# A change to a kernel

A Trainium2 kernel in raw Bass. Each change is traced through the code before it is run; then its result is given, and at the end why.

## The kernel

This version passes the check below. Parts that the changes do not touch are left out, as marked.

~~~python
import concourse.bass as bass
from concourse import mybir
from contextlib import ExitStack, contextmanager
F32 = mybir.dt.float32
BF16 = mybir.dt.bfloat16
I32 = mybir.dt.int32
ALU = mybir.AluOpType
ACT = mybir.ActivationFunctionType
AX = mybir.AxisListType
P = 128
B, L, D = 8, 512, 128
T = L // P
NT = B * T
H, HD = 16, 8
# ... lines 15 to 19 left out
HH = H // 2
VW = 32
class Chain:
    def __init__(self, eng, sem, base=0):
        self.eng, self.sem, self.base, self.n = eng, sem, base, 0
    def add(self, ins):
        ins.then_inc(self.sem, 1)
# ... lines 27 to 32 stand in the diff
            return own.enter_context(nc.sbuf_tensor(name, shape, dt))
        def ps(name, shape, dt=F32):
            return own.enter_context(nc.psum_tensor(name, shape, dt))
        def sem(name):
            return nc.alloc_semaphore(name)
        E = A["gW"].shape[1]
# ... lines 39 to 41 left out
        xn_t = sb("xn_t", [P, 2, T, D], F32)
# ... lines 43 to 49 stand in the diff
        wqk = sb("wqk", [P, 2, D], F32)
# ... lines 51 to 61 left out
        x_in = [sem(f"x_in{u}") for u in range(2)]
# ... lines 63 to 69 stand in the diff
        vg_kept = sem("vg_kept")
        qk_out = [sem(f"qk_out{u}") for u in range(2)]
        x_d = A["x"].rearrange("b (t p) d -> b p t d", p=P)
        block = own.enter_context(nc.Block())
        @block.sync
        def _(sp):
# ... lines 76 to 89 left out
            def store_qk(i, u):
                b = i * 2 + u
                sp.wait_ge(part3, b + 1)
                for n, dst in ((0, R["q_dram"]), (1, R["k_dram"])):
                    sp.dma_start(dst[bass.ds(b, 1)].rearrange("o c p t -> (o p) c t"), qk_p[:, u, n]).then_inc(qk_out[u], 16)
            load_x(0, 0, True)
            load_x(0, 1, True)
            with sp.Fori(1, B // 2) as i:
# ... lines 98 to 111 stand in the diff
            nc.gpsimd.affine_select(out=ident[:], in_=ident[:], compare_op=ALU.not_equal, fill=1.0, base=0,
                                    pattern=[[-1, P]], channel_multiplier=1).then_inc(ident_set, 1)
            for n, stacks in enumerate((R["qs"], R["ks"])):
                nc.gpsimd.memset(stacks[:].bitcast(F32), 0.0).then_inc(stacks_zero, 1)
# ... lines 116 to 126 left out
                    nc.gpsimd.tensor_tensor(R["acc"][:, rows, :], x_t[:, u], xn_t[:, u], ALU.add).then_inc(kept, 1)
                    nc.gpsimd.tensor_copy(R["xn"][:, rows, :], xn_t[:, u]).then_inc(kept, 1)
                    pool.wait_ge(T_kept, b + 1)
                    nc.gpsimd.tensor_copy(R["xnT"][:, bass.ds(b * L, L)], xT_t[:, u]).then_inc(kept, 1)
# ... lines 131 to 205 left out
                        last = nc.tensor.transpose(p_T[:, t * P:(t + 1) * P], xn_t[:, u, t], R["ident"][:])
# ... lines 207 to 217 left out
def attention(nc, ctx, A, R):
    with ExitStack() as own:
        def sb(name, shape, dt):
            return own.enter_context(nc.sbuf_tensor(name, shape, dt))
        def ps(name, shape, dt=F32):
            return own.enter_context(nc.psum_tensor(name, shape, dt))
        def sem(name):
            return nc.alloc_semaphore(name)
# ... lines 226 to 231 left out
        at = sb("at", [P, 2, H, T, HD], F32)
# ... lines 233 to 249 left out
        b_dve_r = sem("b_dve_r")
# ... lines 251 to 257 stand in the diff
        LOADS = 2 * len(ROW_RUNS) * 16
        q_v = R["q_dram"].rearrange("b c (p h) t -> b c p (h t)", p=HD)
        k_v = R["k_dram"].rearrange("b c (p h) t -> b c p (h t)", p=HD)
        block = own.enter_context(nc.Block())
        @block.sync
        def _(sp):
# ... lines 264 to 283 left out
            for u in range(2):
# ... lines 285 to 290 stand in the diff
                sp.wait_ge(at_done, b * 4 + 4)
# ... lines 292 to 295 left out
            def batch(b, u, first=False, maxima=True, stacks=True):
                for hf in range(2):
                    if stacks:
                        sp.wait_ge(pv_done, b * UNITS + (hf + 1) * (UNITS // 2))
                        stack(b + 2, u, hf)
                    if maxima:
                        place_max(b + 1, 1 - u, hf, b * 2 + 3 + hf)
                reshape_out(b, u, first)
            for u in range(2):
                batch(u, u, first=True)
            with sp.Fori(1, B // 2 - 1) as i:
                for u in range(2):
# ... lines 308 to 313 stand in the diff
            nc.gpsimd.tensor_copy(R["identb"][:], R["ident"][:]).then_inc(identb_set, 1)
# ... lines 315 to 320 left out
            def batch(b, u, more):
                rows = bass.ds(b * T, T)
                pool.wait_ge(at_in, b * 16 + 16)
                nc.gpsimd.tensor_tensor(R["acc"][:, rows, :], R["acc"][:, rows, :], att[:, u], ALU.add).then_inc(added, 1)
                if more:
                    place_v(b + 2, u)
# ... lines 327 to 337 stand in the diff
                h, t = n // T, n % T
# ... lines 339 to 379 left out
                    last = nc.tensor.transpose(p_m[:, t * P:(t + 1) * P], os_t[:, t::T], R["ident"][:])
# ... lines 381 to 425 left out
        def _(act):
            def batch(b, first):
                for w in range(UNITS):
                    for x in range(2):
                        act.wait_ge(st_done, b * (2 * UNITS) + 2 * w + x + 1)
                        if x == 0 and not (first and w < 2):
                            act.wait_ge(pv_done, b * UNITS + w - 1)
                        nc.scalar.activation(pr[:, w % 2, 2 * x:2 * x + 2], p_st[:, x], ACT.Exp).then_inc(exp_done, 1)
            batch(0, True)
            with act.Fori(1, B) as b:
                batch(b, False)
# ... lines 437 to 519 left out
def route(nc, ctx, R, tag, w, E, K, TILES):
    gate, slot, chosen, owner = R[tag + "gate"], R[tag + "slot"], R[tag + "chosen"], R[tag + "owner"]
    with ExitStack() as own:
        def sb(name, shape, dt=F32):
            return own.enter_context(nc.sbuf_tensor(tag + name, shape, dt))
        def sem(name):
            return nc.alloc_semaphore(tag + name)
        e_no = sb("e_no", [P, NT, E])
        t_rows = sb("t_rows", [P, E, NT])
        tile_no = sb("tile_no", [P, TILES, E])
# ... lines 530 to 535 left out
        pick = sb("pick", [P, K, NT, E])
# ... lines 537 to 541 left out
        tiles = sb("tiles", [P, E])
        cum = sb("cum", [P, E])
        base = sb("base", [P, E])
# ... lines 545 to 551 stand in the diff
        tables, chain, picked_set, counted = sem("tables"), sem("chain"), sem("picked_set"), sem("counted")
        block = own.enter_context(nc.Block())
# ... lines 554 to 566 left out
        def _(pe):
            pe.wait_ge(tables, 7)
            pe.wait_ge(picked_set, 1)
            nc.tensor.matmul(p_rank[:], below[:], picked[:], start=True, stop=True)
            nc.tensor.matmul(p_total[:], ones[:], picked[:], start=True, stop=True).then_inc(counted, 1)
        @block.vector
        def _(dve):
            steps = Chain(dve, chain)
            def step(ins):
                steps.add(ins)
                steps.settle()
# ... lines 578 to 604 left out
            step(stt(out=place[:], in0=base[:].unsqueeze(2).to_broadcast([P, E, NT]), scalar=float(P), in1=place[:],
                     op0=ALU.mult, op1=ALU.add))
            for k in range(K):
# ... lines 608 to 615 stand in the diff
        def sem(name):
            return nc.alloc_semaphore(name)
        top = own.enter_context(nc.sbuf_tensor("r_top", [P, 3, NT], F32))
        logits, weights = R["logits"], R["weights"]
        chain, shifted, expd = sem("r_chain"), sem("r_shifted"), sem("r_expd")
        block = own.enter_context(nc.Block())
# ... lines 622 to 624 left out
        def _(dve):
# ... lines 626 to 633 left out
            steps.settle()
            nc.vector.tensor_tensor(weights[:], weights[:], by_row(top[:, 2]), ALU.mult)
        @block.scalar
# ... lines 637 to 705 stand in the diff
    C1 = N1 // P
    CF = W2.shape[1] // E
    owner = R[tag + "owner"]
    GROUPS = TILES // GROUP
    with ExitStack() as own:
        def sb(name, shape, dt=F32):
            return own.enter_context(nc.sbuf_tensor(tag + name, shape, dt))
        def sem(name):
            return nc.alloc_semaphore(tag + name)
        xs = sb("xs", [P, 3, GROUP, D])
        xT = sb("xT", [P, 2, GROUP * P])
        w1 = sb("w1t", [P, GROUP, N1])
        w2 = sb("w2t", [P, 3, GROUP, CF, D])
# ... lines 719 to 727 left out
        x_turned, x_kept, w1_kept, w2_kept, h_done, sil_done, hid_done, y_done, y_kept = (
            sem(n) for n in ("x_turned", "x_kept", "w1_kept", "w2_kept", "h_done", "sil_done", "hid_done", "y_done", "y_kept"))
        t_in = table_in.rearrange("(j p) d -> p j d", p=P)
        t_out = table_out.rearrange("(j p) d -> p j d", p=P)
        block = own.enter_context(nc.Block())
        def all_groups(eng, group, lo=0, hi=GROUPS):
# ... lines 734 to 767 left out
                    last = nc.tensor.transpose(p_x[:, n * P:(n + 1) * P], xs[:, u % 3, n], R["ident"][:])
# ... lines 769 to 865 left out
def expert_biases(nc, ctx, A, R, E):
    CF, CS = A["rb1"].shape[1] // P, A["sb1"].shape[1] // P
    with ExitStack() as own:
        rows = own.enter_context(nc.sbuf_tensor("b_rows", [E * CF + CS, P], F32))
        p_b = own.enter_context(nc.psum_tensor("p_b", [P, E * CF + CS], F32))
        b_in, b_turned, w_in = (nc.alloc_semaphore(n) for n in ("b_in", "b_turned", "sw_in"))
        g_set = nc.alloc_semaphore("g_set")
        block = own.enter_context(nc.Block())
        @block.sync
        def _(sp):
            sp.dma_start(rows[0:E * CF], A["rb1"].rearrange("e (c p) -> (e c) p", p=P)).then_inc(b_in, 16)
            sp.dma_start(rows[E * CF:], A["sb1"].rearrange("o (c p) -> (o c) p", p=P)).then_inc(b_in, 16)
            sp.dma_start(R["b2"][0:E], A["rb2"]).then_inc(w_in, 16)
            sp.dma_start(R["b2"][E:E + 1], A["sb2"]).then_inc(w_in, 16)
            sp.dma_start(R["sw1"][:], A["sW1"].rearrange("o p f -> (o p) f")).then_inc(w_in, 16)
            sp.dma_start(R["sw2"][:], A["sW2"].rearrange("o (c p) d -> (o p) c d", p=P)).then_inc(w_in, 16)
            sp.wait_ge(w_in, 64)
        @block.tensor
        def _(pe):
            pe.wait_ge(b_in, 32)
            n = E * CF + CS
            nc.tensor.transpose(p_b[:], rows[:], R["ident"][0:n, 0:n]).then_inc(b_turned, 1)
        @block.vector
        def _(dve):
            nc.vector.memset(R["gates"][:, :, E], 1.0).then_inc(g_set, 1)
# ... lines 891 to 897 stand in the diff
        def sb(name, shape, dt=F32):
            return own.enter_context(nc.sbuf_tensor("s_" + name, shape, dt))
        def sem(name):
            return nc.alloc_semaphore("s_" + name)
# ... lines 902 to 906 left out
# ... lines 907 to 913 stand in the diff
# ... lines 914 to 920 left out
                    last = nc.tensor.transpose(p_g[:, t * P:(t + 1) * P], gs[:, t], R["ident"][:])
# ... lines 922 to 941 left out
        def _(act):
            def batch(b, u, first):
                for c in range(CS):
                    act.wait_ge(h_done, b * CS + c + 1)
                    if c == 0 and not first:
                        act.wait_ge(o_done, b - 1)
                    nc.scalar.activation(hs[:, u, c], p_h[:, c], ACT.Gelu, bias=R["b1T"][:, S0 + c:S0 + c + 1]).then_inc(hs_done, 1)
            for u in range(2):
                batch(u, u, True)
            with act.Fori(1, B // 2) as i:
                for u in range(2):
                    batch(i * 2 + u, u, False)
# ... lines 954 to 996 left out
NS = 16
DR = 128
def norm_and_mix(nc, ctx, A, R):
    E = A["w_router"].shape[0]
    with ExitStack() as own:
        def sb(name, shape, dt=F32):
            return own.enter_context(nc.sbuf_tensor("m_" + name, shape, dt))
        def sem(name):
            return nc.alloc_semaphore("m_" + name)
# ... lines 1006 to 1012 left out
        minus_half = sb("minus_half", [P, T])
        xc = sb("xc", [P, T, D])
        sq = sb("sq", [P, T, D])
        stat = sb("stat", [P, 2, 4, T])
        xs = sb("xs", [P, 2, T, D])
        xn_t = sb("xn_t", [P, 2, T, D])
        hn = sb("hn", [P, T, D])
# ... lines 1020 to 1025 stand in the diff
        w_in, r_turned, r_kept, wtap_set, set_up = sem("w_in"), sem("r_turned"), sem("r_kept"), sem("wtap_set"), sem("set_up")
        x_kept, chain, var_done, rstd_done, xn_done, hn_done, h_ready, added = (
            sem("x_kept"), sem("chain"), sem("var_done"), sem("rstd_done"), sem("xn_done"), sem("hn_done"), sem("h_ready"), sem("added"))
        x_turned, xT_kept, h_turned, hT_kept, g_done, g_kept, c_done, c_kept, copied = (
            sem("x_turned"), sem("xT_kept"), sem("h_turned"), sem("hT_kept"), sem("g_done"), sem("g_kept"), sem("c_done"), sem("c_kept"), sem("copied"))
        block = own.enter_context(nc.Block())
        LOADS = 16 * (6 + NC)
        @block.sync
        def _(sp):
# ... lines 1035 to 1042 left out
            sp.wait_ge(w_in, LOADS)
        @block.gpsimd
        def _(pool):
# ... lines 1046 to 1064 stand in the diff
            for k in range(TAPS):
# ... lines 1066 to 1072 stand in the diff
                def rstd(n):
# ... lines 1074 to 1081 stand in the diff
                dve.wait_ge(hn_done, b + 1)
                steps.add(nc.vector.tensor_tensor(hn[:], hn[:], nw[:, 0].unsqueeze(1).to_broadcast([P, T, D]), ALU.mult))
                steps.settle()
                nc.vector.tensor_tensor(h_t[:, u], hn[:], nw[:, 1].unsqueeze(1).to_broadcast([P, T, D]), ALU.add).then_inc(h_ready, 1)
                dve.wait_ge(g_done, b + 1)
                nc.vector.tensor_copy(R["logits2"][:, bass.ds(b * T, T), :], p_g[:]).then_inc(g_kept, 1)
# ... lines 1088 to 1096 left out
            nc.tensor.transpose(p_g[:].rearrange("p t e -> p (t e)")[:, 0:E], rrows[:], R["ident"][0:E, 0:E]).then_inc(r_turned, 1)
# ... lines 1098 to 1105 left out
                    last = nc.tensor.transpose(p_T[:, 0, t * P:(t + 1) * P], xn_t[:, u, t], R["ident"][:])
# ... lines 1107 to 1111 left out
                    last = nc.tensor.transpose(p_T[:, 1, t * P:(t + 1) * P], h_t[:, u, t], R["ident"][:])
# ... lines 1113 to 1159 left out
def step_sizes(nc, ctx, A, R):
    with ExitStack() as own:
        def sb(name, shape, dt=F32):
            return own.enter_context(nc.sbuf_tensor("d_" + name, shape, dt))
        def sem(name):
            return nc.alloc_semaphore("d_" + name)
        BC = 2 * NS
# ... lines 1167 to 1171 left out
        first = sb("first", [3 * BC, L], BF16)
# ... lines 1173 to 1175 left out
        z_pos = sb("z_pos", [P, NC, L])
        z_ln = sb("z_ln", [P, NC, L])
        p_dr = own.enter_context(nc.psum_tensor("d_p_dr", [P, L], F32))
        p_bc = own.enter_context(nc.psum_tensor("d_p_bc", [3 * BC, L], F32))
# ... lines 1180 to 1186 stand in the diff
        def _(sp):
            sp.dma_start(xpw[:], A["x_proj_w"].rearrange("(c p) n -> p c n", p=P)).then_inc(w_in, 16)
            sp.dma_start(dtw[:], A["dt_proj_w"]).then_inc(w_in, 16)
            for c in range(NC):
                sp.dma_start(dtb[:, c:c + 1], A["dt_proj_b"][c * P:(c + 1) * P].unsqueeze(1)).then_inc(w_in, 16)
        @block.gpsimd
# ... lines 1193 to 1201 stand in the diff
            pe.wait_ge(bcw_set, 1)
            def batch(b, is_first):
                tok = bass.ds(b * L, L)
# ... lines 1205 to 1222 left out
            with pe.Fori(1, B) as b:
                batch(b, False)
        @block.scalar
        def _(act):
            act.wait_ge(w_in, LOADS)
            nc.scalar.activation(R["A_neg"][:], R["A_log"][:], ACT.Exp).then_inc(a_exp, 1)
            def batch(b, is_first):
                act.wait_ge(z_done, b + 1)
                if not is_first:
                    act.wait_ge(d_done, b)
# ... lines 1233 to 1246 left out
        def _(dve):
            dve.wait_ge(a_exp, 1)
            nc.vector.tensor_scalar(R["A_neg"][:], R["A_neg"][:], -1.0, None, ALU.mult)
            def batch(b, is_first):
# ... lines 1251 to 1260 left out
                dve.wait_ge(split, b * 4 + 2)
                nc.vector.tensor_copy(first[BC:2 * BC], rest[BC:2 * BC])
                nc.vector.tensor_copy(first[2 * BC:], rest[2 * BC:]).then_inc(split, 1)
# ... lines 1264 to 1272 stand in the diff
            return own.enter_context(nc.sbuf_tensor("y_" + name, shape, dt))
# ... lines 1274 to 1280 stand in the diff
        du = sb("du", [P, 2, NC, L])
# ... lines 1282 to 1287 left out
        p_b = own.enter_context(nc.psum_tensor("y_p_b", [P, 2, L], F32))
# ... lines 1289 to 1296 stand in the diff
        LOADS = 16 * (1 + NC)
        def on_pool(n, c):
            return (n, c) != (NS - 1, 1)
# ... lines 1300 to 1308 left out
        def _(sp):
            sp.dma_start(opw[:], A["out_proj_w"].rearrange("(c p) d -> p c d", p=P)).then_inc(w_in, 16)
            for c in range(NC):
# ... lines 1312 to 1323 stand in the diff
                    pool.wait_ge(b_kept, b * NS + n + 1)
                    for c in range(NC):
                        if on_pool(n, c):
                            if not (first and n < 2):
                                pool.wait_ge(h_done, b * NS * NC + (n - 2) * NC + c + 1)
                            nc.gpsimd.tensor_tensor(dbu[:, n % 2, c], du[:, u, c], bs[:, n % 2], ALU.mult).then_inc(dbu_done, 1)
            batch(0, 0, True)
            batch(1, 1, False)
            with pool.Fori(1, B // 2) as i:
                for u in range(2):
                    batch(i * 2 + u, u, False)
# ... lines 1335 to 1341 stand in the diff
                    if n == 1:
                        pe.wait_ge(dbu_dve, b * N_DVE)
                nc.tensor.matmul(p_b[:, n % 2], pick[:, n], R["bc"][:, bass.ds(b * L, L)], start=True, stop=True).then_inc(b_done, 1)
# ... lines 1345 to 1353 left out
                    nc.tensor.matmul(p_y[:, c], R["ident"][:], hc[:, n % 2, c], start=n == 0, stop=n == NS - 1).then_inc(y_sum, 1)
# ... lines 1355 to 1388 left out
            def step(b, u):
                nc.scalar.activation(dl[:, u], R["delta"][:, :, bass.ds(b * L, L)], ACT.Copy).then_inc(dl_done, 1)
# ... lines 1391 to 1416 left out
        def _(dve):
# ... lines 1418 to 1422 left out
                nc.vector.tensor_tensor(du[:, u], R["delta"][:, :, tok], R["u"][:, :, tok], ALU.mult).then_inc(du_done, 1)
# ... lines 1424 to 1479 left out
            batch(B - 1, 1, False, after=False)
# ... lines 1481 to 1498 stand in the diff
    with ExitStack() as own:
        def sb(name, shape, dt=F32):
# ... lines 1501 to 1506 stand in the diff
        hid = sb("hid", [P, 2, CF, L])
        p_w = own.enter_context(nc.psum_tensor("v_p_w", [P, 2, CF, P], F32))
        p_h = own.enter_context(nc.psum_tensor("v_p_h", [P, 2, CF, L], F32))
# ... lines 1510 to 1521 stand in the diff
# ... lines 1522 to 1525 left out
                    last = nc.tensor.transpose(p_w[:, 0, c], raw[:, m, c], R["ident"][:])
# ... lines 1527 to 1534 left out
                        last = nc.tensor.matmul(p_h[:, m, c], wT[:, m, c], R["xnT"][:, tok], start=True, stop=True)
# ... lines 1536 to 1548 left out
            with pe.Fori(1, B // 2) as i:
                for u in range(2):
                    hidden(i * 2 + u, False)
# ... lines 1552 to 1557 stand in the diff
                    act.wait_ge(hid_done, b)
                nc.scalar.activation(sil[:], p_h[:, 0], ACT.Silu).then_inc(sil_done, 1)
            batch(0, True)
            with act.Fori(1, B) as b:
# ... lines 1562 to 1567 stand in the diff
            def batch(b, u, first):
                dve.wait_ge(up_done, b + 1)
                dve.wait_ge(sil_done, b + 1)
                if not first:
                    dve.wait_ge(o_done, b - 1)
                nc.vector.tensor_tensor(hid[:, u], sil[:], p_h[:, 1], ALU.mult).then_inc(hid_done, 1)
                dve.wait_ge(o_done, b + 1)
                rows = R["acc"][:, bass.ds(b * T, T), :]
                nc.vector.tensor_tensor(rows, rows, p_o[:, u], ALU.add).then_inc(o_added, 1)
            for u in range(2):
                batch(u, u, True)
# ... lines 1579 to 1599 stand in the diff
        block = own.enter_context(nc.Block())
        @block.sync
        def _(sp):
            sp.dma_start(out.rearrange("b (t p) d -> p (b t) d", p=P), R["acc"][:]).then_inc(stored, 16)
            sp.wait_ge(stored, 16)
@contextmanager
def signals_of_a_part(nc):
    before = nc.snapshot_sems()
# ... lines 1608 to 1610 left out
def two_layers(nc, A, out):
    E0, K0, E1 = A["gW"].shape[1], 3, A["w_router"].shape[0]
    tiles0, tiles1 = whole(most_tiles(K0 * B * L, E0)), whole(most_tiles(B * L, E1))
    CF0, CS = A["rb1"].shape[1] // P, A["sb1"].shape[1] // P
    def dram(name, shape, dt=F32):
        return nc.dram_tensor(name, shape, dt).ap()
    with ExitStack() as ctx:
        R = {}
        def keep(scope, name, shape, dt=F32, tag="sb"):
            R[name] = scope.enter_context(nc.sbuf_tensor(name + "_" + tag, shape, dt))
# ... lines 1621 to 1623 left out
        for tag, E, K, tiles in (("a", E0, K0, tiles0), ("b", E1, 1, tiles1)):
            keep(ctx, tag + "gate", [P, K, NT])
            keep(ctx, tag + "slot", [P, K, NT], I32)
            keep(ctx, tag + "chosen", [P, NT, E])
            keep(ctx, tag + "owner", [P, tiles], I32)
            R[tag + "table"] = dram(tag + "_table", [tiles * P, D])
# ... lines 1630 to 1684 stand in the diff
_INS = {
# ... lines 1686 to 1711 left out
~~~

## The check

Each version is built for the chip and then run in the instruction-level simulator with its race detector on. The run must end, and the outputs must be finite and agree with the reference within bounds. A version can fail by a data race, a semaphore race, a deadlock, NaN or inf, wrong values, a read of memory that it has not written, or a refusal by the build. The simulator fills memory that was never written with NaN and refuses most reads of bytes that still belong to an earlier tile.

## Change 1, to the kernel above

~~~diff
--- before.py
+++ after.py
@@ -27,6 +27,19 @@
         self.n += 1
     def settle(self):
         self.eng.wait_ge(self.sem, self.base + self.n)
+def scatter_rows(nc, R, tag, slot, tiles, sent):
+    for t in tiles:
+        for k in range(slot.shape[1]):
+            nc.gpsimd.indirect_dma_start(
+                out=R[tag + "table"], out_offset=bass.IndirectOffsetOnAxis(ap=slot[:, k, t:t + 1], axis=0),
+                in_=R["xn"][:, t], in_offset=None).then_inc(sent, 16)
+def gather_rows(nc, R, tag, slot, b, got, arrived):
+    K = slot.shape[1]
+    for t in range(T):
+        for k in range(K):
+            nc.gpsimd.indirect_dma_start(
+                out=got[:, t * K + k], out_offset=None, in_=R[tag + "answers"],
+                in_offset=bass.IndirectOffsetOnAxis(ap=slot[:, k, b * T + t:b * T + t + 1], axis=0)).then_inc(arrived, 16)
 def norm_and_project(nc, ctx, A, R):
     with ExitStack() as own:
         def sb(name, shape, dt):
@@ -43,7 +56,8 @@
         xT_t = sb("xT_t", [P, 2, L], F32)
         stat = sb("stat", [P, 2, 4, T], F32)
         minus_half = sb("minus_half", [P, T], F32)
-        qk_f = sb("qk_f", [P, 2, 2, L], F32)
+        zeros = sb("zeros", [P, D], F32)
+        qk_f = R["aw1"][:].rearrange("p e f -> p (e f)")[:, 0:4 * L].rearrange("p (u n t) -> p u n t", u=2, n=2)
         qk_r = sb("qk_r", [P, 2, 2, L], F32)
         qk_p = sb("qk_p", [P, 2, 2, 3, L], BF16)
         wqkv = sb("wqkv", [P, 3 * D], F32)
@@ -63,7 +77,7 @@
         xc_done, sq_done, xn_done, a_dve = sem("xc_done"), sem("sq_done"), sem("xn_done"), sem("a_dve")
         T_done, T_kept, q_done, k_done, vg_done = sem("T_done"), sem("T_kept"), sem("q_done"), sem("k_done"), sem("vg_done")
         part1, rest1, part2, part3 = sem("part1"), sem("rest1"), sem("part2"), sem("part3")
-        stacks_zero = sem("stacks_zero")
+        stacks_zero, zeros_set = sem("stacks_zero"), sem("zeros_set")
         half_set, w_turned = sem("half_set"), sem("w_turned")
         a_act, rstd_done = sem("a_act"), sem("rstd_done")
         kept = sem("kept")
@@ -98,14 +112,21 @@
                 for u in range(2):
                     load_x(i, u, False)
                     store_qk(i - 1, u)
+            sp.wait_ge(zeros_set, 1)
+            for table in (R["atable"], R["btable"]):
+                n = table.shape[0] // P
+                sp.dma_start(table.rearrange("(p a) d -> p a d", p=P),
+                             zeros[:].unsqueeze(1).to_broadcast([P, n, D])).then_inc(R["cleared"], 16)
             for u in range(2):
                 store_qk(B // 2 - 1, u)
             for u in range(2):
                 sp.wait_ge(qk_out[u], 32 * (B // 2))
+            sp.wait_ge(R["cleared"], 32)
         @block.gpsimd
         def _(pool):
             ident = R["ident"]
             nc.gpsimd.memset(minus_half[:], -0.5).then_inc(half_set, 1)
+            nc.gpsimd.memset(zeros[:], 0.0).then_inc(zeros_set, 1)
             pool.wait_ge(half_set, 1)
             nc.gpsimd.memset(ident[:], 0.0).then_inc(ident_set, 1)
             pool.wait_ge(ident_set, 1)
@@ -251,7 +272,7 @@
         b_dve, parts_done, nmT_done, nmT_kept, nm_out = (
             sem("b_dve"), sem("parts_done"), sem("nmT_done"), sem("nmT_kept"), sem("nm_out"))
         nm_in = [sem(f"nm_in{h}") for h in range(2)]
-        identb_set = sem("identb_set")
+        identb_set, scattered, loaded = sem("identb_set"), sem("scattered"), sem("aloaded")
         UNITS = 4 * T
         SCORES = H * T
         ROW_RUNS = [(0, 3), (3, 5), (5, 6)]
@@ -285,6 +306,7 @@
                 sp.dma_start(ks[SR:MR, u], ones[:].unsqueeze(1).to_broadcast([3, H, L])).then_inc(ones_in, 16)
             for h in range(2):
                 place_max(0, 0, h, 1 + h)
+            load_first(sp, R, "a", A["rW1"], loaded)
             def reshape_out(b, u, first):
                 if not first:
                     sp.wait_ge(added, b - 1)
@@ -308,6 +330,7 @@
                     batch(i * 2 + u, u)
             batch(B - 2, 0, stacks=False)
             batch(B - 1, 1, maxima=False, stacks=False)
+            sp.wait_ge(loaded, 16)
         @block.gpsimd
         def _(pool):
             nc.gpsimd.memset(ones[:], 1.0).then_inc(ones_set, 1)
@@ -327,11 +350,17 @@
             pool.wait_ge(va_zero, 2)
             place_v(0, 0)
             place_v(1, 1)
-            with pool.Fori(0, B // 2 - 1) as i:
+            cuts = [0, NT // 2, 3 * NT // 4, NT]
+            scatter_rows(nc, R, "a", R["aslot"], range(cuts[0], cuts[1]), scattered)
+            for u in range(2):
+                batch(u, u, True)
+                scatter_rows(nc, R, "a", R["aslot"], range(cuts[u + 1], cuts[u + 2]), scattered)
+            with pool.Fori(1, B // 2 - 1) as i:
                 for u in range(2):
                     batch(i * 2 + u, u, True)
             for u in range(2):
                 batch(B - 2 + u, u, False)
+            pool.wait_ge(scattered, 16 * R["aslot"].shape[1] * NT)
         @block.tensor
         def _(pe):
             def max_scores(b, u, n, first=False):
@@ -545,7 +574,6 @@
         place = sb("place", [P, E, NT])
         prod = sb("prod", [P, NT, E])
         slot_f = sb("slot_f", [P, K, NT])
-        passed = sb("passed", [P, TILES, E])
         owner_f = sb("owner_f", [P, TILES])
         p_rank = own.enter_context(nc.psum_tensor(tag + "p_rank", [P, E, NT], F32))
         p_total = own.enter_context(nc.psum_tensor(tag + "p_total", [P, E, NT], F32))
@@ -608,8 +636,8 @@
                 step(tt(prod[:], pick[:, k], place[:].rearrange("p e t -> p t e"), ALU.mult))
                 step(nc.vector.tensor_reduce(slot_f[:, k], prod[:], AX.X, ALU.add))
             step(nc.vector.tensor_copy(slot[:], slot_f[:]))
-            step(tt(passed[:], tile_no[:], cum[:].unsqueeze(1).to_broadcast([P, TILES, E]), ALU.is_ge))
-            step(nc.vector.tensor_reduce(owner_f[:], passed[:], AX.X, ALU.add))
+            step(tt(tile_no[:], tile_no[:], cum[:].unsqueeze(1).to_broadcast([P, TILES, E]), ALU.is_ge))
+            step(nc.vector.tensor_reduce(owner_f[:], tile_no[:], AX.X, ALU.add))
             step(nc.vector.tensor_scalar(owner[:], owner_f[:], float(E - 1), None, ALU.min))
 def softmax_weights(nc, ctx, R, E):
     with ExitStack() as own:
@@ -637,69 +665,20 @@
         def _(act):
             act.wait_ge(shifted, 1)
             nc.scalar.activation(weights[:], weights[:], ACT.Exp).then_inc(expd, 1)
-def scatter_rows(nc, ctx, tag, slot, rows, K, table):
-    with ExitStack() as own:
-        sent = nc.alloc_semaphore(tag + "sent")
-        block = own.enter_context(nc.Block())
-        @block.gpsimd
-        def _(pool):
-            for t in range(NT):
-                for k in range(K):
-                    nc.gpsimd.indirect_dma_start(
-                        out=table, out_offset=bass.IndirectOffsetOnAxis(ap=slot[:, k, t:t + 1], axis=0),
-                        in_=rows[:, t], in_offset=None).then_inc(sent, 16)
-            pool.wait_ge(sent, 16 * K * NT)
-def gather_rows(nc, ctx, R, tag, slot, K, table):
-    gate = R[tag + "gate"] if K > 1 else None
-    DEPTH = 4
-    with ExitStack() as own:
-        got = own.enter_context(nc.sbuf_tensor(tag + "got", [P, DEPTH, K, D], F32))
-        arrived = [nc.alloc_semaphore(tag + f"arrived{n}") for n in range(DEPTH)]
-        taken = nc.alloc_semaphore(tag + "taken")
-        block = own.enter_context(nc.Block())
-        @block.gpsimd
-        def _(pool):
-            for t in range(NT):
-                if t >= DEPTH:
-                    pool.wait_ge(taken, K * (t - DEPTH + 1))
-                for k in range(K):
-                    nc.gpsimd.indirect_dma_start(
-                        out=got[:, t % DEPTH, k], out_offset=None, in_=table,
-                        in_offset=bass.IndirectOffsetOnAxis(ap=slot[:, k, t:t + 1], axis=0)).then_inc(arrived[t % DEPTH], 16)
-        @block.vector
-        def _(dve):
-            for t in range(NT):
-                dve.wait_ge(arrived[t % DEPTH], 16 * K * (t // DEPTH + 1))
-                for k in range(K):
-                    acc, row = R["acc"][:, t], got[:, t % DEPTH, k]
-                    if k:
-                        dve.wait_ge(taken, K * t + k)
-                    if gate is None:
-                        ins = nc.vector.tensor_tensor(acc, acc, row, ALU.add)
-                    else:
-                        ins = nc.vector.scalar_tensor_tensor(out=acc, in0=row, scalar=gate[:, k, t:t + 1], in1=acc,
-                                                             op0=ALU.mult, op1=ALU.add)
-                    ins.then_inc(taken, 1)
 GROUP = 4
 def whole(tiles):
     return -(-tiles // GROUP) * GROUP
 PER_LOAD = 4
-def load_experts(sp, R, tag, w1_d, w2_d, loaded):
+def load_first(sp, R, tag, w1_d, loaded):
     sp.dma_start(R[tag + "w1"][:], w1_d.rearrange("e p f -> p e f")).then_inc(loaded, 16)
+def load_second(sp, R, tag, w2_d, loaded):
     E, C = w2_d.shape[0], w2_d.shape[1] // P
-    for lo in range(0, E, PER_LOAD):
+    starts = range(0, E, PER_LOAD)
+    for lo in starts:
         hi = min(lo + PER_LOAD, E)
         sp.dma_start(R[tag + "w2"][:, lo * C:hi * C],
                      w2_d[lo:hi].rearrange("e (c p) d -> p (e c) d", p=P)).then_inc(loaded, 16)
-def expert_loads(E):
-    return 16 + 16 * len(range(0, E, PER_LOAD))
-def load_phase(nc, R, tag, w1, w2):
-    loaded = nc.alloc_semaphore(tag + "loaded")
-    with nc.Block() as block:
-        @block.sync
-        def _(sp):
-            load_experts(sp, R, tag, w1, w2, loaded)
-            sp.wait_ge(loaded, expert_loads(w1.shape[0]))
+    return len(starts)
 def expert_tiles(nc, R, tag, TILES, E, table_in, table_out, gated):
     W1, W2 = R[tag + "w1"], R[tag + "w2"]
     N1 = W1.shape[2]
@@ -891,7 +870,7 @@
             nc.vector.tensor_tensor(R["gates"][:, :, 0:E], R["achosen"][:], R["weights"][:], ALU.mult).then_inc(g_set, 1)
             dve.wait_ge(b_turned, 1)
             nc.vector.tensor_copy(R["b1T"][:], p_b[:])
-def shared_expert(nc, ctx, R, E):
+def shared_expert(nc, ctx, A, R, E):
     CS = R["sw2"].shape[1]
     S0 = R["b1T"].shape[1] - CS
     with ExitStack() as own:
@@ -907,7 +886,12 @@
         p_o = own.enter_context(nc.psum_tensor("s_p_o", [P, 2, T, D], F32))
         h_done, hs_done, gs_done, g_turned, g_kept, o_done, o_added = (
             sem(n) for n in ("h_done", "hs_done", "gs_done", "g_turned", "g_kept", "o_done", "o_added"))
+        loaded = sem("loaded")
         block = own.enter_context(nc.Block())
+        @block.sync
+        def _(sp):
+            loads = load_second(sp, R, "a", A["rW2"], loaded)
+            sp.wait_ge(loaded, 16 * loads)
         @block.tensor
         def _(pe):
             def hidden(b, first):
@@ -1020,6 +1004,9 @@
         h_t = sb("h_t", [P, 2, T, D])
         xT_t = sb("xT_t", [P, 2, L])
         hT_t = sb("hT_t", [P, 2, TAPS - 1 + L])
+        K = R["aslot"].shape[1]
+        got = R["bw1"][:].rearrange("p e f -> p (e f)")[:, 0:2 * T * K * D].rearrange("p (u r d) -> p u r d", u=2, d=D)
+        arrived, taken = [sem(f"arrived{u}") for u in range(2)], sem("taken")
         p_T = own.enter_context(nc.psum_tensor("m_p_T", [P, 2, L], F32))
         p_g = own.enter_context(nc.psum_tensor("m_p_g", [P, T, E], F32))
         p_c = own.enter_context(nc.psum_tensor("m_p_c", [P, 4, L], F32))
@@ -1046,19 +1033,22 @@
             nc.gpsimd.memset(minus_half[:], -0.5).then_inc(set_up, 1)
             nc.gpsimd.memset(hT_t[:, :, 0:TAPS - 1], 0.0).then_inc(set_up, 1)
             pool.wait_ge(set_up, 2)
-            with pool.Fori(0, B // 2) as i:
-                for u in range(2):
-                    b = i * 2 + u
-                    rows = bass.ds(b * T, T)
-                    pool.wait_ge(var_done, b * 2 + 1)
-                    nc.gpsimd.tensor_tensor(stat[:, 0, 3], stat[:, 0, 1], minus_half[:], ALU.pow).then_inc(rstd_done, 1)
-                    pool.wait_ge(xn_done, b + 1)
-                    nc.gpsimd.tensor_copy(R["xn"][:, rows, :], xn_t[:, u]).then_inc(copied, 1)
-                    pool.wait_ge(var_done, b * 2 + 2)
-                    nc.gpsimd.tensor_tensor(stat[:, 1, 3], stat[:, 1, 1], minus_half[:], ALU.pow).then_inc(rstd_done, 1)
-                    nc.gpsimd.tensor_tensor(R["acc"][:, rows, :], xs[:, u], xn_t[:, u], ALU.add).then_inc(copied, 1)
-                    pool.wait_ge(xT_kept, b + 1)
-                    nc.gpsimd.tensor_copy(R["xnT"][:, bass.ds(b * L, L)], xT_t[:, u]).then_inc(copied, 1)
+            for b in range(2):
+                gather_rows(nc, R, "a", R["aslot"], b, got[:, b], arrived[b])
+            for b in range(B):
+                u, rows = b % 2, slice(b * T, (b + 1) * T)
+                pool.wait_ge(var_done, b * 2 + 1)
+                nc.gpsimd.tensor_tensor(stat[:, 0, 3], stat[:, 0, 1], minus_half[:], ALU.pow).then_inc(rstd_done, 1)
+                pool.wait_ge(xn_done, b + 1)
+                nc.gpsimd.tensor_copy(R["xn"][:, rows, :], xn_t[:, u]).then_inc(copied, 1)
+                pool.wait_ge(var_done, b * 2 + 2)
+                nc.gpsimd.tensor_tensor(stat[:, 1, 3], stat[:, 1, 1], minus_half[:], ALU.pow).then_inc(rstd_done, 1)
+                nc.gpsimd.tensor_tensor(R["acc"][:, rows, :], xs[:, u], xn_t[:, u], ALU.add).then_inc(copied, 1)
+                pool.wait_ge(xT_kept, b + 1)
+                nc.gpsimd.tensor_copy(R["xnT"][:, b * L:(b + 1) * L], xT_t[:, u]).then_inc(copied, 1)
+                if b + 2 < B:
+                    pool.wait_ge(taken, b + 1)
+                    gather_rows(nc, R, "a", R["aslot"], b + 2, got[:, u], arrived[u])
         @block.vector
         def _(dve):
             dve.wait_ge(w_in, LOADS)
@@ -1066,7 +1056,7 @@
                 nc.vector.tensor_tensor(wtap[:, k], inw[:, 0:DI], taps[:, :, k], ALU.mult).then_inc(wtap_set, 1)
             dve.wait_ge(r_turned, 1)
             nc.vector.tensor_copy(rT[:], p_g[:].rearrange("p t e -> p (t e)")[:, 0:E]).then_inc(r_kept, 1)
-            STEPS = 12
+            STEPS = 11 + (K - 1) * T
             def batch(i, u, first):
                 b = i * 2 + u
                 steps = Chain(dve, chain, b * STEPS)
@@ -1074,8 +1064,18 @@
                     return lambda: dve.wait_ge(rstd_done, b * 2 + n)
                 if not first:
                     dve.wait_ge(copied, b * 3 - 3)
-                steps.add(nc.vector.tensor_copy(xs[:, u], R["acc"][:, bass.ds(b * T, T), :]))
-                steps.settle()
+                dve.wait_ge(arrived[u], i * (16 * K * T) + 16 * K * T)
+                for k in range(K):
+                    if k:
+                        steps.settle()
+                    for t in range(T):
+                        last = nc.vector.scalar_tensor_tensor(
+                            out=xs[:, u, t], in0=got[:, u, t * K + k], scalar=R["agate"][:, k, bass.ds(b * T + t, 1)],
+                            in1=R["acc"][:, bass.ds(b * T + t, 1), :] if k == 0 else xs[:, u, t], op0=ALU.mult, op1=ALU.add)
+                        if k < K - 1:
+                            steps.add(last)
+                last.then_inc(taken, 1)
+                dve.wait_ge(taken, b + 1)
                 norm_chain(nc, dve, var_done, steps, xs[:, u], xc[:], sq[:], stat[:, 0], xn_t[:, u], xn_done, rstd(1))
                 dve.wait_ge(xn_done, b + 1)
                 norm_chain(nc, dve, var_done, steps, xn_t[:, u], xc[:], sq[:], stat[:, 1], hn[:], hn_done, rstd(2))
@@ -1180,7 +1180,9 @@
         p_z = own.enter_context(nc.psum_tensor("d_p_z", [P, NC, L], F32))
         w_in, bcw_set, a_exp, dr_done, dr_kept, bc_done, z_done, z_read, z_chain, ln_done, d_done = (
             sem(n) for n in ("w_in", "bcw_set", "a_exp", "dr_done", "dr_kept", "bc_done", "z_done", "z_read", "z_chain", "ln_done", "d_done"))
-        split = sem("split")
+        split, pick_set = sem("split"), sem("pick_set")
+        got = sb("got", [P, 2, T, D])
+        arrived, taken = [sem(f"arrived{u}") for u in range(2)], sem("taken")
         block = own.enter_context(nc.Block())
         LOADS = 16 * (2 + NC)
         @block.sync
@@ -1193,9 +1195,22 @@
         def _(pool):
             pool.wait_ge(w_in, LOADS)
             nc.gpsimd.tensor_copy(bcw[:], xpw[:, :, DR:].unsqueeze(2).to_broadcast([P, NC, 3, BC])).then_inc(bcw_set, 1)
-            with pool.Fori(0, B) as b:
+            for b in range(2):
+                gather_rows(nc, R, "b", R["bslot"], b, got[:, b], arrived[b])
+            pick = R["pick"]
+            nc.gpsimd.memset(pick[:], 1.0).then_inc(pick_set, 1)
+            for b in range(B):
                 pool.wait_ge(ln_done, b + 1)
-                nc.gpsimd.tensor_tensor(R["delta"][:, :, bass.ds(b * L, L)], z_pos[:], z_ln[:], ALU.add).then_inc(d_done, 1)
+                nc.gpsimd.tensor_tensor(R["delta"][:, :, b * L:(b + 1) * L], z_pos[:], z_ln[:], ALU.add).then_inc(d_done, 1)
+                if b + 2 < B:
+                    pool.wait_ge(taken, b + 1)
+                    gather_rows(nc, R, "b", R["bslot"], b + 2, got[:, b % 2], arrived[b % 2])
+                if b < 3:
+                    pool.wait_ge(pick_set, b + 1)
+                    pool.wait_ge(d_done, b + 1)
+                    part = pick[b * BC:(b + 1) * BC]
+                    nc.gpsimd.affine_select(out=part, in_=part, compare_op=ALU.is_equal, fill=0.0, base=0,
+                                            pattern=[[-1, BC], [0, P]], channel_multiplier=1).then_inc(pick_set, 1)
         @block.tensor
         def _(pe):
             pe.wait_ge(w_in, LOADS)
@@ -1264,9 +1279,18 @@
                 dve.wait_ge(split, b * 4 + 3)
                 nc.vector.tensor_copy(R["bc"][BC:2 * BC, tok], first[BC:2 * BC])
                 nc.vector.tensor_tensor(R["bc"][2 * BC:, tok], rest[2 * BC:], first[2 * BC:], ALU.subtract).then_inc(split, 1)
+            def add_experts(i, u):
+                dve.wait_ge(arrived[u], i * (16 * T) + 16 * T)
+                rows = R["acc"][:, bass.ds((i * 2 + u) * T, T), :]
+                nc.vector.tensor_tensor(rows, rows, got[:, u], ALU.add).then_inc(taken, 1)
             batch(0, True)
-            with dve.Fori(1, B) as b:
-                batch(b, False)
+            add_experts(0, 0)
+            batch(1, False)
+            add_experts(0, 1)
+            with dve.Fori(1, B // 2) as i:
+                for u in range(2):
+                    batch(i * 2 + u, False)
+                    add_experts(i, u)
 def state_space(nc, ctx, A, R):
     with ExitStack() as own:
         def sb(name, shape, dt=F32):
@@ -1274,7 +1298,7 @@
         def sem(name):
             return nc.alloc_semaphore("y_" + name)
         BC = 2 * NS
-        pick = sb("pick", [3 * BC, BC, P], BF16)
+        pick = R["pick"]
         opw = sb("opw", [P, NC, D])
         dpar = sb("dpar", [P, NC])
         dl = sb("dl", [P, 2, NC, L])
@@ -1289,8 +1313,8 @@
         p_c = own.enter_context(nc.psum_tensor("y_p_c", [P, 2, L], F32))
         p_y = own.enter_context(nc.psum_tensor("y_p_y", [P, NC, L], F32))
         p_o = own.enter_context(nc.psum_tensor("y_p_o", [P, T, D], F32))
-        (w_in, pick_set, du_done, b_done, c_done, b_kept, da_done, dbu_done, dbu_dve, h_done, hc_done, y_sum, yu, yz_done, o_done, o_added) = (
-            sem(n) for n in ("w_in", "pick_set", "du_done", "b_done", "c_done", "b_kept", "da_done", "dbu_done", "dbu_dve", "h_done",
+        (w_in, du_done, b_done, c_done, b_kept, da_done, dbu_done, dbu_dve, h_done, hc_done, y_sum, yu, yz_done, o_done, o_added) = (
+            sem(n) for n in ("w_in", "du_done", "b_done", "c_done", "b_kept", "da_done", "dbu_done", "dbu_dve", "h_done",
                              "hc_done", "y_sum", "yu", "yz_done", "o_done", "o_added"))
         dl_done = sem("dl_done")
         block = own.enter_context(nc.Block())
@@ -1312,12 +1336,6 @@
                 sp.dma_start(dpar[:, c:c + 1], A["D_param"][c * P:(c + 1) * P].unsqueeze(1)).then_inc(w_in, 16)
         @block.gpsimd
         def _(pool):
-            nc.gpsimd.memset(pick[:], 1.0).then_inc(pick_set, 1)
-            for r in range(3):
-                pool.wait_ge(pick_set, r + 1)
-                part = pick[r * BC:(r + 1) * BC]
-                nc.gpsimd.affine_select(out=part, in_=part, compare_op=ALU.is_equal, fill=0.0, base=0,
-                                        pattern=[[-1, BC], [0, P]], channel_multiplier=1).then_inc(pick_set, 1)
             def batch(b, u, first):
                 pool.wait_ge(du_done, b + 1)
                 for n in range(NS):
@@ -1335,7 +1353,6 @@
         @block.tensor
         def _(pe):
             pe.wait_ge(w_in, LOADS)
-            pe.wait_ge(pick_set, 4)
             def spread_b(b, n, first):
                 if not (first and n < 2):
                     pe.wait_ge(b_kept, b * NS + n - 1)
@@ -1481,18 +1498,6 @@
             times_c(B - 1, NS - 1, False)
             gate(B - 1, 1)
             add_out(B - 1)
-def scale_rows(nc, ctx, R):
-    with ExitStack() as own:
-        score = own.enter_context(nc.sbuf_tensor("z_score", [P, NT], F32))
-        scored = nc.alloc_semaphore("z_scored")
-        block = own.enter_context(nc.Block())
-        @block.scalar
-        def _(act):
-            nc.scalar.activation(score[:], R["bgate"][:, 0], ACT.Sigmoid).then_inc(scored, 1)
-        @block.vector
-        def _(dve):
-            dve.wait_ge(scored, 1)
-            nc.vector.tensor_tensor(R["xn"][:], R["xn"][:], score[:].unsqueeze(2).to_broadcast([P, NT, D]), ALU.mult)
 def shared_gated(nc, ctx, A, R):
     F = A["w_gate"].shape[0]
     CF = F // P
@@ -1501,6 +1506,7 @@
             return own.enter_context(nc.sbuf_tensor("v_" + name, shape, dt))
         def sem(name):
             return nc.alloc_semaphore("v_" + name)
+        score = sb("score", [P, NT])
         raw = sb("raw", [P, 3, CF, P])
         wT = sb("wT", [P, 3, CF, P])
         sil = sb("sil", [P, CF, L])
@@ -1510,12 +1516,21 @@
         p_o = own.enter_context(nc.psum_tensor("v_p_o", [P, 2, T, D], F32))
         w_in, w_turned, w_kept, gate_done, up_done, sil_done, hid_done, o_done, o_added = (
             sem(n) for n in ("w_in", "w_turned", "w_kept", "gate_done", "up_done", "sil_done", "hid_done", "o_done", "o_added"))
+        scored, scaled, scattered, loaded = sem("scored"), sem("scaled"), sem("scattered"), sem("bloaded")
         block = own.enter_context(nc.Block())
+        @block.gpsimd
+        def _(pool):
+            pool.wait_ge(scaled, 1)
+            scatter_rows(nc, R, "b", R["bslot"], range(NT), scattered)
+            pool.wait_ge(scattered, 16 * NT)
         @block.sync
         def _(sp):
             sp.dma_start(raw[:, 0], A["w_gate"].rearrange("(c p) d -> p c d", p=P)).then_inc(w_in, 16)
             sp.dma_start(raw[:, 1], A["w_up"].rearrange("(c p) d -> p c d", p=P)).then_inc(w_in, 16)
             sp.dma_start(raw[:, 2], A["w_down"].rearrange("d (c p) -> d c p", p=P)).then_inc(w_in, 16)
+            load_first(sp, R, "b", A["gate_up"], loaded)
+            loads = 1 + load_second(sp, R, "b", A["down"], loaded)
+            sp.wait_ge(loaded, 16 * loads)
         @block.tensor
         def _(pe):
             pe.wait_ge(w_in, 48)
@@ -1552,6 +1567,7 @@
                     output(i * 2 + u, u, False)
         @block.scalar
         def _(act):
+            nc.scalar.activation(score[:], R["bgate"][:, 0], ACT.Sigmoid).then_inc(scored, 1)
             def batch(b, first):
                 act.wait_ge(gate_done, b + 1)
                 if not first:
@@ -1562,6 +1578,9 @@
                 batch(b, False)
         @block.vector
         def _(dve):
+            dve.wait_ge(scored, 1)
+            nc.vector.tensor_tensor(R["xn"][:], R["xn"][:], score[:].unsqueeze(2).to_broadcast([P, NT, D]),
+                                    ALU.mult).then_inc(scaled, 1)
             for m in range(3):
                 dve.wait_ge(w_turned, m + 1)
                 nc.vector.tensor_copy(wT[:, m], p_w[:, 0]).then_inc(w_kept, 1)
@@ -1579,21 +1598,6 @@
             with dve.Fori(1, B // 2) as i:
                 for u in range(2):
                     batch(i * 2 + u, u, False)
-def clear_tables(nc, ctx, R):
-    with ExitStack() as own:
-        zeros = own.enter_context(nc.sbuf_tensor("t_zeros", [P, D], F32))
-        zeros_set, cleared = (nc.alloc_semaphore("t_" + n) for n in ("zeros_set", "cleared"))
-        block = own.enter_context(nc.Block())
-        @block.vector
-        def _(dve):
-            nc.vector.memset(zeros[:], 0.0).then_inc(zeros_set, 1)
-        @block.sync
-        def _(sp):
-            sp.wait_ge(zeros_set, 1)
-            for table in (R["atable"], R["btable"]):
-                n = table.shape[0] // P
-                sp.dma_start(table.rearrange("(p a) d -> p a d", p=P), zeros[:].unsqueeze(1).to_broadcast([P, n, D])).then_inc(cleared, 16)
-            sp.wait_ge(cleared, 32)
 def store_acc(nc, ctx, R, out):
     with ExitStack() as own:
         stored = nc.alloc_semaphore("stored")
@@ -1630,55 +1634,49 @@
             R[tag + "answers"] = dram(tag + "_answers", [tiles * P, D])
         R["q_dram"], R["k_dram"] = dram("q_parts", [B, 3, P, L], BF16), dram("k_parts", [B, 3, P, L], BF16)
         R["at_dram"], R["nm_dram"] = dram("heads_out", [2, L * D]), dram("max_rows", [2, 3 * HH, L], BF16)
-        clear_tables(nc, ctx, R)
+        R["cleared"] = nc.alloc_semaphore("cleared")
         with ExitStack() as first, signals_of_a_part(nc):
             keep(first, "xn", [P, NT, D])
             keep(first, "xnT", [P, B * L])
             keep(first, "logits", [P, NT, E0])
             keep(first, "weights", [P, NT, E0])
+            keep(first, "aw1", [P, E0, CF0 * P])
             with ExitStack() as heads:
                 keep(heads, "v", [P, NT, D])
                 keep(heads, "qs", [P, 2, H, L], BF16)
                 keep(heads, "ks", [P, 2, H, L], BF16)
                 norm_and_project(nc, ctx, A, R)
+                softmax_weights(nc, ctx, R, E0)
+                route(nc, ctx, R, "a", R["weights"][:], E0, K0, tiles0)
                 attention(nc, ctx, A, R)
+            keep(first, "aw2", [P, E0 * CF0, D])
             keep(first, "gates", [P, NT, E0 + 1])
             keep(first, "b1T", [P, E0 * CF0 + CS])
             keep(first, "b2", [E0 + 1, D])
             keep(first, "sw1", [P, CS * P])
             keep(first, "sw2", [P, CS, D])
-            keep(first, "aw1", [P, E0, CF0 * P])
-            keep(first, "aw2", [P, E0 * CF0, D])
-            softmax_weights(nc, ctx, R, E0)
-            route(nc, ctx, R, "a", R["weights"][:], E0, K0, tiles0)
-            scatter_rows(nc, ctx, "a", R["aslot"], R["xn"], K0, R["atable"])
             expert_biases(nc, ctx, A, R, E0)
-            shared_expert(nc, ctx, R, E0)
-            load_phase(nc, R, "a", A["rW1"], A["rW2"])
+            shared_expert(nc, ctx, A, R, E0)
             expert_tiles(nc, R, "a", tiles0, E0, R["atable"], R["aanswers"], False)
-            gather_rows(nc, ctx, R, "a", R["aslot"], K0, R["aanswers"])
         with ExitStack() as states:
             keep(states, "u", [P, NC, B * L])
             keep(states, "g", [P, NC, B * L])
             keep(states, "A_log", [P, NC, NS])
             keep(states, "A_neg", [P, NC, NS])
-            with ExitStack() as rows:
-                keep(rows, "xn", [P, NT, D], tag="second")
-                keep(rows, "xnT", [P, B * L], tag="second")
-                keep(rows, "logits2", [P, NT, E1])
-                norm_and_mix(nc, ctx, A, R)
-                route(nc, ctx, R, "b", R["logits2"][:], E1, 1, tiles1)
-                scale_rows(nc, ctx, R)
-                scatter_rows(nc, ctx, "b", R["bslot"], R["xn"], 1, R["btable"])
-                shared_gated(nc, ctx, A, R)
             with ExitStack() as experts:
                 keep(experts, "bw1", [P, E1, A["gate_up"].shape[2]])
                 keep(experts, "bw2", [P, E1 * A["down"].shape[1] // P, D])
-                load_phase(nc, R, "b", A["gate_up"], A["down"])
+                with ExitStack() as rows:
+                    keep(rows, "xn", [P, NT, D], tag="second")
+                    keep(rows, "xnT", [P, B * L], tag="second")
+                    keep(rows, "logits2", [P, NT, E1])
+                    norm_and_mix(nc, ctx, A, R)
+                    route(nc, ctx, R, "b", R["logits2"][:], E1, 1, tiles1)
+                    shared_gated(nc, ctx, A, R)
                 expert_tiles(nc, R, "b", tiles1, E1, R["btable"], R["banswers"], True)
-            gather_rows(nc, ctx, R, "b", R["bslot"], 1, R["banswers"])
             keep(states, "delta", [P, NC, B * L])
             keep(states, "bc", [3 * 2 * NS, B * L], BF16)
+            keep(states, "pick", [3 * 2 * NS, 2 * NS, P], BF16)
             step_sizes(nc, ctx, A, R)
             state_space(nc, ctx, A, R)
         store_acc(nc, ctx, R, out)
~~~

### Trace

1. Hunks in order.
 - New helpers `scatter_rows` and `gather_rows`: indirect DMAs on `nc.gpsimd`, +16 each.
 - `norm_and_project`: `qk_f` becomes a view of `R["aw1"]`; new `zeros` and `zeros_set`; the clearing of both tables moves here, on `R["cleared"]`.
 - `attention`: `load_first` into `aw1` (`loaded`), scatter into `atable` (`scattered`), Pool loop partly unrolled.
 - `route`: `passed` goes, `tile_no` is overwritten.
 - Old scatter, gather and load phases are removed; `load_first` and `load_second` replace them.
 - `shared_expert`: loads `aw2`.
 - `norm_and_mix`: gathers into a view of `bw1`, gate-weighted sum into `xs`, STEPS changes.
 - `step_sizes`: gathers into `got`, `add_experts`, builds `R["pick"]`; `state_space` drops its own `pick`.
 - `shared_gated`: score, scaling, scatter, loads of `bw1` and `bw2`.
 - `two_layers`: `route` "a" goes before `attention`; scopes are regrouped.

2. `qk_f`. Does anything else use those bytes? The view takes the first 4*512 = 2048 floats of `aw1`. The first load into `aw1` is in `attention`, after the block of `norm_and_project` has closed. That E0*CF0*128 reaches 2048 cannot be computed, since the input shapes are left out. `keep(first, "aw1", ...)` now stands before the call, so the name exists and is F32.

3. Clearing tables. Pool writes `zeros` with `.then_inc(zeros_set, 1)`; sp has `sp.wait_ge(zeros_set, 1)` before the two DMAs; `sp.wait_ge(R["cleared"], 32)` ends the queue. Two DMAs give 32. The first scatter into `atable` is two parts later and into `btable` much later. `cleared` is allocated before `signals_of_a_part`, so the snapshot does not drop it.

4. `softmax_weights` and `route` "a" before `attention`. They need `logits`; `norm_and_project` takes `E` from `gW`, and the line that stores `logits` is left out, but nothing in `attention`'s printed lines writes it. `weights`, `aslot`, `agate`, `achosen` and `aowner` live in `first` or `ctx`, outside `heads`. Later `expert_biases` reads `R["achosen"]` and `R["weights"]`, both still alive.

5. `route` in place. `tile_no` is input and output of one same-shape `is_ge`, element by element, followed by `steps.settle()`. The reduce reads it afterwards. The 2x port hazard concerns shifted overlap, and this is exact overlap. No later printed line reads `tile_no`.

6. `attention` on Pool. Cuts are 0, 16, 24, 32. The scatter issues 16*3 + 8*3 + 8*3 = 96 DMAs, and the final wait is 16*3*32 = 1536 = 96*16. Batches 0 and 1 are static, then `Fori(1, 3)` gives 2 to 5, then 6 and 7: eight in all, as before. Source `xn` is only read here in printed lines; `batch` writes `acc`. Pool never waits on the scatter mid-way, so the scatter adds no cycle. `loaded` gets one +16 and `sp.wait_ge(loaded, 16)` at the end.

7. `shared_expert` loads `aw2`, which is kept after `heads` closes and before `expert_biases`. `load_second` returns the number of DMAs, and 16*loads is waited for in the same block. `expert_tiles` comes next, so the removed `load_phase` wait has its replacement for both weights: `aw1` in `attention`, `aw2` here.

8. `norm_and_mix`, Pool. `got` is 2*4*3*128 = 3072 floats of `bw1`, shaped [P, 2, 12, 128]; `got[:, t * K + k]` runs 0 to 11. Batches 0 and 1 are issued up front. Each adds 12*16 = 192 to `arrived[u]`. Vector waits for i*192 + 192: batch 0 192, batch 4 (i=2) 576, batch 7 (i=3, u=1) 768. Can batch b+2 fill the count early? It is issued only after `pool.wait_ge(taken, b + 1)`, and `taken` comes after Vector's wait on `arrived[u]`. Closed: one semaphore per buffer, as the Trainium skill's DMA page asks for DMAs in flight.

9. `norm_and_mix`, Vector. With K=3, k=0 and k=1 each add 4 to `chain`, with a settle before k=1 and before k=2; k=2 ends with `last.then_inc(taken, 1)`. Added: 8. The old STEPS of 12 held one copy, leaving 11; 11 + (3-1)*4 = 19. It agrees.
 Are the k=2 operations for t=0..2, which have no increment, covered by `taken`? The skill's PSUM page calls the Vector queue strict FIFO, and its Vector page says that the next operation does not start until the pipe empties. `dve.wait_ge(taken, b + 1)` then precedes the norm's read of `xs`. The same idiom stands in `step_sizes`, where two copies share one `split` increment.

10. `acc` in that batch. Vector reads row b*T+t at k=0; Pool overwrites those rows after `var_done >= b*2+2`, which follows on Vector. `xs[:, u]` was last read by Pool in batch b-2; `copied >= b*3-3` covers all of batch b-1. No conflict.
 Operand shapes: `in1` at k=0 is `R["acc"][:, bass.ds(b * T + t, 1), :]`, [P, 1, D], while `out` and `in0` are [P, D]. The element count is 128 on each side, and the stream is the same. Whether the builder compares ranks is not shown, so this stays a doubt and not a fault. The scalar is [P, 1] per partition, F32.

11. `bw1` reuse. The last gathers are awaited by Vector within the block; `load_first` "b" fills `bw1` in `shared_gated`, two blocks later. `expert_tiles` "b" then reads the weights.

12. `shared_gated`. Scalar's first instruction computes `score`; Vector waits for `scored`, scales `xn`, increments `scaled`; Pool waits, then issues 32 scatters and waits for 16*32. PE reads `xnT`, not `xn`, so scaling disturbs nothing. sp waits for 16*loads, where `loads` is 1 + the number from `load_second`. No wait runs backward.

13. `step_sizes`. Each batch is 4 gathers, 64 on `arrived[u]`; Vector waits for i*64 + 64, ending at 256 for i=3. Pool at b waits for `ln_done`, writes delta, waits for `taken >= b+1`. Is there a cycle? Vector's `add_experts(b)` follows its batch b; Scalar's batch b+1 waits only for `d_done`, already issued by then. Vector's batch b feeds on PE and its own splits in printed lines, so it does not wait for Pool's gather b+2. Trips: batches 0 and 1 static, then 2 to 7. `acc` is not touched by another engine there.

14. `pick`. The memset gives 1; selects at b=0,1,2 wait for 1, 2, 3. Total 4 inside this block. PE's dropped `pe.wait_ge(pick_set, 4)` in `state_space` is replaced by the end of the block, which code such as the unsignalled copy into `R["b1T"]` already relies on. Partitions 0, 32 and 64 hold the 96 rows; `pick` is kept before `step_sizes`.

15. Space. `aw1` now lives beside `heads`, and `bw1`, `bw2` beside `rows`; the E and CF sizes are left out, so no total can be formed. `passed`, the separate `qk_f` and the old `got` were removed in return.

16. Weighing. No race, cycle or wrong count was found. The riskiest new access is the gather into the `bw1` view reused every second batch; `pool.wait_ge(taken, b + 1)` closes it. What stays open is space and the [P, 1, D] operand, both of which would surface as a refusal by the build. The forecast is a pass.

Verdict before the run: it passes the check (chance of passing: 77 in 100).

### Result

The version failed with a data race.

~~~text
RaceCondition: Serialization hazard (Pool instruction with Q7 core 2 reading SBUF partitions 32-47 then Pool instruction with Q7 core 0 reading SBUF partitions 32-47): the earlier instruction completes at semaphore $171 >= 128 and engine Pool has only waited for $171 >= 64 when the current instruction issues; two Q7 cores both reading, or both writing, the same 16 SBUF partitions at the same time can corrupt data and hang the Pool engine (seen on trn2 hardware). Make the Pool engine wait for the earlier instruction's completion before it issues the current one.
Earlier instruction:
I-13550 :  PL DMACopy out=[dt.float32@d_got_set+384:[[1024, 128], [1, 128]]] in=[dt.float32@b_answers_set:[[128, 6144], [1, 128]], dt.int32@bslot_sb_set+11:[[32, 128], [1, 1]], R[Pool_last_index_13548]] queue=qPoolDynamic mode=Copy oob_is_err=True cce_op=AluOpType.bypass single_packet=False ant_dge_precooked=False  update:S[d_arrived0]+=16
Current instruction:
I-13571 :  PL TensorScalarAffineSelect wait:S[d_d_done]>=2 out=[dt.bfloat16@pick_sb_set+131072:[[4096, 32], [1, 4096]]] in=[R[Pool_zero], dt.bfloat16@pick_sb_set+131072:[[4096, 32], [1, 4096]]] base=0 pattern=[[-1, 32], [0, 128]] channel_multiplier=1 compare_op=AluOpType.is_equal fill_value=nan  update:S[d_pick_set]++1
~~~

## Trying a fix

The current instruction is the select in `step_sizes` at b=1: its wait is `d_done` >= 2 and `part` is `pick[32:64]`. Q7 cores are counted from that start partition, so core 0 reads partitions 32-47. The earlier instruction is the gather with `bslot` column 11, that is b=2, t=3, whose index read puts core 2 on 32-47. It was issued at b=0 and completes at `arrived0` >= 128; the wait on `taken` only implies batch 0's 64. Change 1 set this off by moving the selects from `state_space` among unfinished gathers. The b=2 select, from partition 64, has the same slip. A repair must finish every select before the first gather. Building `pick` at the head of the queue does so without draining gathers; waiting for `pick_set` >= 4 also guards the full-height `bcw` copy.

~~~diff
--- before.py
+++ after.py
@@ -1194,10 +1194,16 @@
         @block.gpsimd
         def _(pool):
+            pick = R["pick"]
+            nc.gpsimd.memset(pick[:], 1.0).then_inc(pick_set, 1)
+            for r in range(3):
+                pool.wait_ge(pick_set, r + 1)
+                part = pick[r * BC:(r + 1) * BC]
+                nc.gpsimd.affine_select(out=part, in_=part, compare_op=ALU.is_equal, fill=0.0, base=0,
+                                        pattern=[[-1, BC], [0, P]], channel_multiplier=1).then_inc(pick_set, 1)
+            pool.wait_ge(pick_set, 4)
             pool.wait_ge(w_in, LOADS)
             nc.gpsimd.tensor_copy(bcw[:], xpw[:, :, DR:].unsqueeze(2).to_broadcast([P, NC, 3, BC])).then_inc(bcw_set, 1)
             for b in range(2):
                 gather_rows(nc, R, "b", R["bslot"], b, got[:, b], arrived[b])
-            pick = R["pick"]
-            nc.gpsimd.memset(pick[:], 1.0).then_inc(pick_set, 1)
             for b in range(B):
                 pool.wait_ge(ln_done, b + 1)
@@ -1206,10 +1212,4 @@
                     pool.wait_ge(taken, b + 1)
                     gather_rows(nc, R, "b", R["bslot"], b + 2, got[:, b % 2], arrived[b % 2])
-                if b < 3:
-                    pool.wait_ge(pick_set, b + 1)
-                    pool.wait_ge(d_done, b + 1)
-                    part = pick[b * BC:(b + 1) * BC]
-                    nc.gpsimd.affine_select(out=part, in_=part, compare_op=ALU.is_equal, fill=0.0, base=0,
-                                            pattern=[[-1, BC], [0, P]], channel_multiplier=1).then_inc(pick_set, 1)
         @block.tensor
         def _(pe):
~~~

The memset and three selects raise `pick_set` to 4, each waiting for the one before, and no gather, copy or delta add starts until then. The later Pool operations in this block start at partition 0, so cores and partitions agree. The sequence waits only on Pool itself, so no cycle arises, and space is unchanged. A fault hidden in the rest of `step_sizes` or in `state_space` remains possible, but their printed counts close, so a pass is likely. Chance of passing: 88 in 100.

The patched version passed the check.

The run confirms the cure: all three selects finish before any gather is issued. The patched version was not run on a chip. The change's overlap of the selects with the gathers is given up, and the `bcw` copy now waits for them. The cause's "A repair must finish every select before the first gather" is too strict: waiting for the outstanding gathers before each select from partition 32 or 64, and for that select before the next Pool instruction that starts at partition 0, would also keep them apart.

## Why change 1 failed

The rule is the message's: in a Pool compute instruction the Q7 cores are counted from the operand's start partition, so one partition can belong to different cores in two instructions. Before the change the selects stood first in the Pool block of `state_space`, two blocks later than the last gather, with nothing outstanding but their own `pick_set` chain. A trn2 chip would be at risk: the hazard is real there.

The trace in hindsight. Step 14 stopped short. Its counts hold: it says "The memset gives 1; selects at b=0,1,2 wait for 1, 2, 3" and "Partitions 0, 32 and 64 hold the 96 rows". It counted semaphores and rows, and assumed that ordering the selects against each other was enough. Their new neighbours on Pool were never weighed. The printed code shows them: `gather_rows(... b + 2 ...)` is issued just before the select, and no Pool wait there names `arrived`.

Step 9 leaned on the pipe emptying. The Trainium skill's Vector page warns that this is no visibility fence; the explicit `dve.wait_ge(taken, b + 1)` on the last of a FIFO queue is what the code offers, and the patched version keeps those lines. Step 16's open doubts, space and the [P, 1, D] operand, caused no refusal: the version was built. Its "No race, cycle or wrong count was found" inherits step 14's gap, and the riskiest access was not the gather into the `bw1` view but the selects in `step_sizes`.

Three smaller slips did not decide the result. Step 10 says that `copied >= b*3-3` covers all of batch b-1; at three increments a batch it covers batches up to b-2, which is all that `xs[:, u]` needs. Step 3 puts the first scatter into `atable` two parts later; `attention` is the third part after `norm_and_project`. Step 13 says that Scalar "waits only for `d_done`", but the printed code also has `act.wait_ge(z_done, b + 1)`.

To carry over. When a Pool compute instruction on a slice that starts at a nonzero partition is moved among other Pool instructions, indirect DMAs included, find those that give the same partitions to a different core, because the slice's cores are counted from its start partition. Where both instructions read, or both write, those partitions, check that Pool waits for the completion of each such earlier instruction before it issues the slice's, and for the slice's before it issues each such later one.
